# A change to a kernel

A Trainium2 kernel in raw Bass for eight cores. Each change is traced through the code before it is run; then its result is given, and at the end why.

## The inputs

From the reference program:

~~~python
kernel_name = 'mk_prb_d1_jaxref_2048_f175f1'
def setup_inputs(seed: int = 0):
    np.random.seed(seed)
    _w = jnp.asarray
    def _L0_attn_setup():
        import jax, jax.numpy as jnp
        import numpy as np
        D_MODEL = 2048
        D_INNER = 4096
        LN_EPS = 1e-05
        key = jax.random.key(seed)
        k1, k2, k3, k4 = jax.random.split(key, 4)
        B, S = (2, 4096)
        x = jax.random.normal(k1, (B, S, D_MODEL), dtype=jnp.float32)
        gamma = jnp.ones((D_MODEL,), dtype=jnp.float32)
        beta = jnp.zeros((D_MODEL,), dtype=jnp.float32)
        W_in = jax.random.normal(k2, (2 * D_INNER, D_MODEL), dtype=jnp.float32) * 0.02
        W_out = jax.random.normal(k3, (D_MODEL, D_INNER), dtype=jnp.float32) * 0.02
        dt_min, dt_max = (0.001, 0.1)
        dt = jax.random.uniform(k4, (D_INNER,), dtype=jnp.float32) * (dt_max - dt_min) + dt_min
        return {'x': x, 'gamma': gamma, 'beta': beta, 'W_in': W_in, 'W_out': W_out, 'dt': dt}
    _L0_attn_in = _L0_attn_setup()
    def _L0_ffn_setup():
        import jax, jax.numpy as jnp
        import numpy as np
        ZERO_POINT = 128.0
        def _dequant(wq, scale):
            return (wq.astype(jnp.float32) - ZERO_POINT) * scale[:, None]
        key = jax.random.key(seed)
        ks = jax.random.split(key, 7)
        H, I = (2048, 8192)
        B, S = (2, 2048)
        hidden_state = jax.random.normal(ks[0], (B, S, H), dtype=jnp.float32)
        gate_w = jax.random.randint(ks[1], (I, H), 0, 256, dtype=jnp.int32)
        up_w = jax.random.randint(ks[2], (I, H), 0, 256, dtype=jnp.int32)
        down_w = jax.random.randint(ks[3], (H, I), 0, 256, dtype=jnp.int32)
        gate_scale = jax.random.uniform(ks[4], (I,), dtype=jnp.float32) * 0.02
        up_scale = jax.random.uniform(ks[5], (I,), dtype=jnp.float32) * 0.02
        down_scale = jax.random.uniform(ks[6], (H,), dtype=jnp.float32) * 0.02
        return {'hidden_state': hidden_state, 'gate_w': gate_w, 'gate_scale': gate_scale, 'up_w': up_w, 'up_scale': up_scale, 'down_w': down_w, 'down_scale': down_scale}
    _L0_ffn_in = _L0_ffn_setup()
    _d = {
        "L0_attn_x": _L0_attn_in["x"],
        "L0_attn_gamma": _L0_attn_in["gamma"],
        "L0_attn_beta": _L0_attn_in["beta"],
        "L0_attn_W_in": _L0_attn_in["W_in"],
        "L0_attn_W_out": _L0_attn_in["W_out"],
        "L0_attn_dt": _L0_attn_in["dt"],
        "L0_ffn_gate_w": _L0_ffn_in["gate_w"],
        "L0_ffn_gate_scale": _L0_ffn_in["gate_scale"],
        "L0_ffn_up_w": _L0_ffn_in["up_w"],
        "L0_ffn_up_scale": _L0_ffn_in["up_scale"],
        "L0_ffn_down_w": _L0_ffn_in["down_w"],
        "L0_ffn_down_scale": _L0_ffn_in["down_scale"],
    }
    _x0 = _d["L0_attn_x"]
    _d["L0_attn_x"] = jax.random.normal(jax.random.fold_in(jax.random.key(seed), 1), (16, 2048, 2048), dtype=_x0.dtype)
    del _x0
    return _d
~~~

## The kernel

This version passes the check below. Parts that the changes do not touch are left out, as marked.

~~~python
import numpy as np
from contextlib import ExitStack
import concourse.bass as bass
import concourse.mybir as mybir
import concourse.bass_utils as _bu
from concourse.bass_utils import run_bass_kernel_spmd
_orig_run_command = _bu.run_command
def _run_command_ldwopt(argv, **kwargs):
    argv = [a.replace("--enable-ldw-opt=false", "--enable-ldw-opt=true")
            if isinstance(a, str) else a for a in argv]
    return _orig_run_command(argv, **kwargs)
if _bu.run_command is not _run_command_ldwopt:
    _bu.run_command = _run_command_ldwopt
F32 = mybir.dt.float32
BF16 = mybir.dt.bfloat16
I32 = mybir.dt.int32
AF = mybir.ActivationFunctionType
ALU = mybir.AluOpType
AX = mybir.AxisListType
D = 2048
DI = 4096
II = 8192
TPC = 4096
TILE = 1024
NT = TPC // TILE
EPS = 1e-5
H = 512
BANK = {5: 0, 3: 0, 6: 0, 2: 1, 4: 1, 7: 1, 1: 2}
FIRST = (2, 5, 1)
ORDER = (2, 5, 1, 4, 3, 7, 6)
R_W = 7
R_RAW = 3
SEQ = []
# ... lines 34 to 45 left out
NG = len(SEQ)
GI = {g: i for i, g in enumerate(SEQ)}
PROD = []
# ... lines 49 to 59 left out
NM = len(PROD)
STEPS = []
# ... lines 62 to 69 left out
IDX = {pm: i + 1 for i, pm in enumerate(PROD)}
UNITS = [g for g in SEQ if g[0] in "zgpu" or g[2] % 2 == 0]
NU = len(UNITS)
ND = sum(g[0] == "d" for g in UNITS)
D_OF = {u: sum(g[0] == "d" for g in UNITS[:u]) for u in range(NU)}
def loaded(t, u):
    kind, _, hc = UNITS[u]
    return kind == "d" and (t > 1 or (t == 1 and hc < 4))
def stored(t, u):
    kind, _, hc = UNITS[u]
    return kind == "d" and ((t == 0 and hc < 4) or (t == 1 and hc >= 4))
def both_groups(u):
    gi = GI[UNITS[u]]
    return sorted([(gi, m) for m in ORDER] + [(gi + 1, m) for m in ORDER], key=IDX.get)
def slots_of(t):
    out = []
    for u, (kind, n, hc) in enumerate(UNITS):
        gi = GI[(kind, n, hc)]
        for j, m in enumerate(ORDER):
            if loaded(t, u):
                out.append((u, both_groups(u)[2 * j:2 * j + 2], j))
            elif kind in "bd":
                out.append((u, [(gi, m), (gi + 1, m)], j))
            else:
                out.append((u, [(gi, m)], j))
    return sorted(out, key=lambda x: IDX[x[1][0]])
SLOTS = [s + (t,) for t in range(NT) for s in slots_of(t)]
NSLOT = len(SLOTS) // NT
SLOT_OF = {(t,) + pm: (place, h) for _, pms, place, t in SLOTS for h, pm in enumerate(pms)}
FREE, S_BEFORE, V_UPTO, A_UPTO, S_UPTO = [], [], [], [], []
PIECE = {}
# ... lines 101 to 109 left out
    elif _pms[0][1] in (3, 4):
# ... lines 111 to 121 left out
FORMED = [(t, u) for t in range(NT) for u in range(NU) if not loaded(t, u)]
F_OF = {tu: f for f, tu in enumerate(FORMED)}
U_SLOTS = {}
for _n, _s in enumerate(SLOTS):
    U_SLOTS.setdefault((_s[3], _s[0]), []).append(_n)
U_FIRST = {tu: min(ns) for tu, ns in U_SLOTS.items()}
U_LAST = {tu: max(ns) for tu, ns in U_SLOTS.items()}
INT_UPTO = []
# ... lines 130 to 133 left out
def counts(kinds):
    out, n = [], 0
    for g in SEQ:
        n += g[0] in kinds
        out.append(n)
    return out
N_AC = counts("zgpu")
N_L = counts("bd")
N_D = counts("d")
N_ZP = counts("zp")
N_O = counts("gubd")
N_GU = counts("gu")
N_G = counts("g")
FIRST_LOAD = {}
for _n, _s in enumerate(SLOTS):
    if loaded(_s[3], _s[0]):
        FIRST_LOAD.setdefault(_s[3], _n)
def upto(table, G):
    t, gi = divmod(G, NG)
    return table[-1] * t + table[gi]
def kind_of(G):
    return SEQ[G % NG][0]
def mdone(G, m):
    t, gi = divmod(G, NG)
    return t * NM + IDX[(gi, m)]
def build():
    nc = bass.Bass("TRN2", target_bir_lowering=False)
    x_td = nc.dram_tensor("x_td", [TPC, D], F32, kind="ExternalInput")
    x_dt = nc.dram_tensor("x_dt", [D, TILE], F32, kind="ExternalInput")
    x_ln = nc.dram_tensor("x_ln", [NT - 1, 32, 128, 512], F32, kind="ExternalInput")
    w_a = nc.dram_tensor("w_a", [32, 128, 4096], F32, kind="ExternalInput")
    w_b = nc.dram_tensor("w_b", [16, 128, 4096], F32, kind="ExternalInput")
    w_c = nc.dram_tensor("w_c", [64, 128, 4096], I32, kind="ExternalInput")
    w_d = nc.dram_tensor("w_d", [32, 128, 4096], I32, kind="ExternalInput")
    gamma_pm = nc.dram_tensor("gamma_pm", [128, 16], F32, kind="ExternalInput")
    beta_pm = nc.dram_tensor("beta_pm", [128, 16], F32, kind="ExternalInput")
    sg_pm = nc.dram_tensor("sg_pm", [128, 64], F32, kind="ExternalInput")
    su_pm = nc.dram_tensor("su_pm", [128, 64], F32, kind="ExternalInput")
    sd_pm = nc.dram_tensor("sd_pm", [128, 16], F32, kind="ExternalInput")
    dt_pm = nc.dram_tensor("dt_pm", [128, 32], F32, kind="ExternalInput")
    out_dt = nc.dram_tensor("out_dt", [D, TPC], F32, kind="ExternalOutput")
    w_scr = nc.dram_tensor("w_scr", [ND, 128, 14, H], BF16)
    x_scr = nc.dram_tensor("x_scr", [NT, 2, 4, 128, 4096], BF16)
    base_scr = nc.dram_tensor("base_scr", [NT, 16, 128, TILE], F32)
    rows_scr = nc.dram_tensor("rows_scr", [NT, 4, 3, 2, 128], F32)
    st = ExitStack()
    with st:
        def sem(name):
            return st.enter_context(nc.semaphore(name))
        def sems(name, n):
            return [sem(f"{name}{j}") for j in range(n)]
        def sb(name, shape, dt_):
            return st.enter_context(nc.sbuf_tensor(name, shape, dt_))
# ... lines 187 to 199 left out
        a_rs = sem("a_rs")
# ... lines 201 to 206 left out
        g_stg = sem("g_stg")
        g_base = sem("g_base")
# ... lines 209 to 227 left out
        s_x = sems("s_x", 4)
        v_xs = sem("v_xs")
        s_base = sems("s_base", 8)
        s_ost = sems("s_ost", 8)
        a_s2 = sem("a_s2")
        a_s5 = sem("a_s5")
        v_u = sem("v_u")
        g_u = sem("g_u")
        v_v = sem("v_v")
        a_v = sem("a_v")
        a_y2 = sem("a_y2")
        a_x2 = sem("a_x2")
        v_y2 = sem("v_y2")
        v_x2 = sem("v_x2")
        v_y3 = sem("v_y3")
        v_x3 = sem("v_x3")
        g_a = sem("g_a")
        a_sg = sem("a_sg")
        v_clip = sem("v_clip")
# ... lines 247 to 251 left out
        suc = sb("suc", [128, 64], F32)
        sdc = sb("sdc", [128, 16], F32)
        dtw = sb("dtw", [128, 32], F32)
        dts = sb("dts", [128, 4], F32)
        X = sb("X", [128, 7 * 4096], BF16)
        acc = sb("acc", [128, 16 * TILE], F32)
        hop = sb("hop", [128, 4 * 7 * H], BF16)
        W = sb("W", [128, R_W * 1024], BF16)
        raw = sb("raw", [128, R_RAW * 4096], BF16)
        T = sb("T", [128, 4 * H], F32)
        sgb = sb("sgb", [128, 4 * H], BF16)
        LN = sb("LN", [128, 2304], F32)
        psx = st.enter_context(nc.psum_tensor("psx", [128, H], F32))
        ps = [st.enter_context(nc.psum_tensor(f"ps{s}", [128, 3 * H], F32)) for s in range(2)]
        ln_row = LN[:, 0:768]
        ln_x = LN[:, 768:1280]
        ln_n = LN[:, 1280:1792]
        ln_o = [LN[:, 1792:2048].bitcast(BF16), LN[:, 2048:2304].bitcast(BF16)]
        st_buf = LN[:, 768:1792]
        bst = LN[:, 1792:1984]
        mv = LN[:, 1984:2000]
        st3 = LN[:, 2000:2024]
        ve = LN[:, 2024:2032]
        nt_ = LN[:, 2032:2040]
        def xt_chunk(c):
            src = X[:, c * 4096:(c + 1) * 4096] if c < 7 else hop[:, 0:4096]
            return src.bitcast(F32)
        x2t = [hop[:, 0:4096].bitcast(F32), hop[:, 4096:8192].bitcast(F32)]
        rs_row = hop[:, 10240:14336].bitcast(F32)
        stage = [LN[:, 512:768].bitcast(BF16), LN[:, 2048:2304].bitcast(BF16)]
        mup = LN[0:96, 0:512].bitcast(BF16)
        mu96 = sgb[:, 1024:1792]
        frac = LN[:, 2040:2041].bitcast(BF16)[:, 0:1]
        ident = sgb[:, 512:640]
        ones = sgb[:, 640:768]
        sp3 = [sgb[:, 768 + 32 * i:768 + 32 * i + 24] for i in range(3)]
        rem = sgb[:, 864:912].bitcast(F32)
        dsp = [sgb[:, 912 + 2 * i:914 + 2 * i] for i in range(3)]
        row_t = LN[0:24, 2048:2176]
        ident_n = LN[:, 0:64].bitcast(BF16)
        ones_n = LN[:, 64:128].bitcast(BF16)
        sp3_n = [LN[:, 128 + 16 * i:144 + 16 * i].bitcast(BF16)[:, 0:24] for i in range(3)]
        rem_n = LN[:, 176:200]
        def srow(r, h):
            j = 2 * r + h
            return ps[j // 3][:, (j % 3) * H:(j % 3 + 1) * H]
        def half(buf, h):
            return buf.rearrange("p (k n) -> p k n", k=2)[:, :, h * H:(h + 1) * H]
        def piece0(i):
            return i // 4, i // 2 % 2, i % 2
        def both(row):
            return row.unsqueeze(1).broadcast_to([128, 2, H])
        XB = (2, 6, 7, 5)
        def xsum(m, c):
            return 4 * (1, 4, 3, 7, 6).index(m) + c + 1
        def xop(m, kt, n=1):
            return X[:, (m - 1) * 4096 + kt * H:(m - 1) * 4096 + (kt + n) * H]
        def hopm(q, m):
            o = (q * 7 + m - 1) * H
            return hop[:, o:o + H]
        def bank(G, m):
            b = BANK[m]
            return ps[G % 2][:, b * H:(b + 1) * H]
        def tmp(G, j):
            o = ((G % 2) * 2 + j) * H
            return T[:, o:o + H]
        def accq(hc, r, c):
            o = (hc + 8 * r) * TILE + c * H
            return acc[:, o:o + H]
        def blk4(j):
            return sgb[:, j * H:(j + 1) * H]
        def wslot(N):
            place = SLOTS[N][2]
            return W[:, place * 1024:(place + 1) * 1024]
        def rawb(f, b):
            o = (f % R_RAW) * 4096 + b * 1024
            return raw[:, o:o + 1024]
        def pair_of(G):
            return upto(N_GU, G) - (kind_of(G) in "gu")
        def pe(e):
# ... lines 332 to 355 left out
            def turn_rows(t):
                e.wait_ge(g_id, 2 * t + 4)
                e.wait_ge(v_sp, t + 2)
                for i in range(3):
                    mm = e.matmul(psx[0:24, 0:128], sp3_n[i], ident_n, start=(i == 0), stop=(i == 2),
                                  skip_group_check=True)
                mm.then_inc(p_rows, 1)
            for t in range(NT):
                for gi, m, k0, k1 in STEPS:
                    kind, n, hc = SEQ[gi]
                    G = NG * t + gi
# ... lines 367 to 396 left out
                    elif m == 1 and G >= 2:
                        e.wait_ge(v_v, G - 1)
                    elif m == 4:
                        e.wait_ge(a_s2, G + 1)
                    elif m == 3 and kind in "zgpu":
                        e.wait_ge(v_u, upto(N_AC, G))
                    elif m == 3:
                        e.wait_ge(a_s5, upto(N_L, G))
                    elif m == 7 and kind in "zp":
                        e.wait_ge(a_y2, upto(N_ZP, G))
                    elif m == 7:
                        e.wait_ge(v_y2, upto(N_O, G))
                    elif m == 6 and kind in "zp":
                        e.wait_ge(a_x2, upto(N_ZP, G))
                    elif m == 6:
                        e.wait_ge(v_x2, upto(N_O, G))
                    w0 = ring * 1024 + part * H
                    if t == 0 and kind == "b" and n == 0 and m in (4, 3):
# ... lines 415 to 425 left out
        def sp(e):
# ... lines 427 to 434 left out
            def store_rows(t):
                e.wait_ge(a_rows, t)
                for r in range(3):
                    e.dma_start(rows_scr[t][:, r].rearrange("s h n -> h s n"),
                                row_t[r * 8:(r + 1) * 8, :]).then_inc(s_rows, 16)
            def store_piece(i):
                kp, k2, h = piece0(i)
                e.wait_ge(g_stg, i + 1)
                e.dma_start(x_scr[0, 1][2 * k2 + h][:, kp * H:(kp + 1) * H], stage[i % 2]).then_inc(s_stg[i % 2], 16)
            for i in range(16):
                store_piece(i)
            def store_slot(N):
                u, pms, place, _ = SLOTS[N]
                e.wait_ge(v_fill, V_UPTO[N])
                e.wait_ge(a_fill, A_UPTO[N])
                i, j = (both_groups(u).index(pm) for pm in pms)
                e.dma_start(w_scr[D_OF[u]][:, i:j + 1:j - i],
                            wslot(N).rearrange("p (h n) -> p h n", h=2)).then_inc(s_wst[place], 16)
            def load_slot(N):
                u, pms, place, _ = SLOTS[N]
                e.wait_ge(p_m, FREE[N])
                if S_BEFORE[N]:
                    e.wait_ge(s_wst[place], 16 * S_BEFORE[N])
                i = both_groups(u).index(pms[0])
                e.dma_start(wslot(N).rearrange("p (h n) -> p h n", h=2),
                            w_scr[D_OF[u]][:, i:i + 2]).then_inc(s_wl[place], 16)
            X_AT = {(1, 2): 0, (1, 1): 1, (1, 3): 2, (2, 2): 3, (3, 2): 4, (3, 1): 5, (4, 2): 6, (4, 1): 7}
            def load_x(t, which, last, i):
                j = (0, 3, 2, 1)[i // 2]
                m, k = XB[j], i % 2
                e.wait_ge(p_m, mdone(last, m))
                e.dma_start(xop(m, 4 * k, 4), x_scr[t, which][j][:, k * 2048:(k + 1) * 2048]).then_inc(s_x[j], 16)
            def store_out(t, hc):
                e.wait_ge(g_a, 2 * upto(N_L, NG * t + GI[("d", 7, hc)]))
                for r in range(2):
                    k = hc + 8 * r
                    e.dma_start(out_dt[k * 128:(k + 1) * 128, t * TILE:(t + 1) * TILE],
                                acc[:, k * TILE:(k + 1) * TILE]).then_inc(s_ost[hc], 16)
            def load_base(t, hc):
                e.wait_ge(s_ost[hc], 32 * t)
                for r in range(2):
                    k = hc + 8 * r
                    e.dma_start(acc[:, k * TILE:(k + 1) * TILE], base_scr[t, k]).then_inc(s_base[hc], 16)
            def load_stat(t, i):
                if i:
                    e.wait_ge(v_bst, 32 * (t + 1) + 2 * i)
                r0 = (t + 1) * TILE + (i // 2) * 128
                e.dma_start(st_buf, x_td[r0:r0 + 128, (i % 2) * 1024:(i % 2 + 1) * 1024]).then_inc(s_st, 16)
            def load_ln(t, c):
                LU = 32 * t + c
                e.wait_ge(s_lb, 32 * LU)
                if c % 8 == 0:
                    e.wait_ge(g_n2, LU)
                    e.dma_start(ln_row, rows_scr[t + 1, c // 8].rearrange("r h n -> (r h n)")
                                .partition_broadcast(128)).then_inc(s_lnx, 16)
                e.dma_start(ln_x, x_ln[t, c]).then_inc(s_lnx, 16)
            def store_ln(t, c, which):
                sbk, kp = divmod(c, 8)
                e.wait_ge(a_lo[which], 32 * t + c + 1)
                o = kp * H + sbk * 128
                e.dma_start(x_scr[t + 1, which][:, :, o:o + 128].rearrange("j p n -> p j n"),
                            ln_o[which].rearrange("p (j n) -> p j n", j=4)).then_inc(s_lo[which], 16)
            def store_base(t, c):
                sbk, kp = divmod(c, 8)
                e.wait_ge(g_lb, 32 * t + c + 1)
                dst = base_scr[t + 1].rearrange("(k2 k) p (h s n) -> k p k2 h s n", k2=2, h=2, s=4)
                src = ln_x.rearrange("p (k h n) -> p k h n", k=2, h=2)
                for k2 in range(2):
                    e.dma_start(dst[kp, :, k2, :, sbk, :], src[:, k2]).then_inc(s_lb, 16)
            def gi_of(kind, n):
                return 2 * n + (kind == "g")
            nxt_st = nxt_ld = 0
            for t in range(NT):
                more = t + 1 < NT
                for i, (gi, m) in enumerate(PROD):
                    kind, n, hc = SEQ[gi]
                    while nxt_ld < len(SLOTS) and FREE[nxt_ld] <= NM * t + i:
                        u, _, _, tl = SLOTS[nxt_ld]
                        if loaded(tl, u):
                            if nxt_ld == FIRST_LOAD[tl]:
                                for r in range(R_W):
                                    e.wait_ge(s_wst[r], 16 * max(S_UPTO[x] for x in range(tl * NSLOT)
                                                                 if SLOTS[x][2] == r))
                            load_slot(nxt_ld)
                        nxt_ld += 1
                    while nxt_st < len(SLOTS) and FREE[nxt_st] + 3 <= NM * t + i:
                        u, _, _, tl = SLOTS[nxt_st]
                        if stored(tl, u):
                            store_slot(nxt_st)
                        nxt_st += 1
                    if t == 0 and i < 16:
                        store_piece(16 + i)
                    if kind == "b" and n == 3 and (hc, m) in X_AT:
                        if t == 0 and (hc, m) == (1, 2):
                            for j in range(2):
                                e.wait_ge(s_stg[j], 16 * 16)
                        load_x(t, 1, NG * t + GI[("g", 15, 0)], X_AT[hc, m])
                    elif kind == "d" and n == 7 and more and (hc, m) in X_AT:
                        if (hc, m) == (1, 2):
                            e.wait_ge(s_lo[0], 16 * 32 * (t + 1))
                            e.wait_ge(s_lo[1], 16 * 32 * (t + 1))
# ... lines 536 to 570 left out
        def pool(e):
            def load_raw(f):
                t, u = FORMED[f]
                kind, n, hc = UNITS[u]
                if f >= R_RAW:
                    tp, up = FORMED[f - R_RAW]
                    e.wait_ge(v_fill, V_UPTO[U_LAST[tp, up]])
                    e.wait_ge(a_fill, A_UPTO[U_LAST[tp, up]])
                if kind in "zg":
                    src = w_a[2 * n + (kind == "g")]
                elif kind in "pu":
                    src = w_c[2 * n + (kind == "u")]
                elif kind == "b":
                    src = w_b[4 * n + hc // 2]
                else:
                    src = w_d[4 * n + hc // 2]
                r = f % R_RAW
                e.dma_start(raw[:, r * 4096:(r + 1) * 4096], src).then_inc(s_raw[r], 16)
            def identity(n, to, ones):
                e.memset(ones, 1.0).then_inc(g_id, 1)
                e.wait_ge(g_id, 2 * n + 1)
                e.affine_select(to, ones, [[-1, 128]], ALU.is_equal, 0.0, base=0,
                                channel_multiplier=1).then_inc(g_id, 1)
# ... lines 594 to 598 left out
            def ln_part1(t, c):
                LU = 32 * t + c
# ... lines 601 to 607 left out
                e.wait_ge(g_sub, LU + 1)
                e.tensor_tensor(n2, n2, rs.unsqueeze(1).broadcast_to([128, 2, 256]), ALU.mult).then_inc(g_n1, 1)
                e.wait_ge(g_n1, LU + 1)
                e.tensor_tensor(ln_x, ln_x, ln_n, ALU.add).then_inc(g_lb, 1)
            def ln_part2(t, c):
                LU = 32 * t + c
                n2 = ln_n.rearrange("p (k n) -> p k n", k=2)
                e.wait_ge(a_lo[1], LU + 1)
                e.tensor_tensor(n2, n2, ln_row[:, 512:768].unsqueeze(1).broadcast_to([128, 2, 256]),
                                ALU.mult).then_inc(g_n2, 1)
            def start_piece(i):
                kp, k2, h = piece0(i)
                x = acc[:, (kp + 8 * k2) * TILE + h * H:(kp + 8 * k2) * TILE + (h + 1) * H]
                e.wait_ge(a_rs, 4)
                e.wait_ge(v_sub, 2 * kp + h + 1)
                if i >= 2:
                    e.wait_ge(s_stg[i % 2], 16 * (i // 2))
                e.tensor_tensor(stage[i % 2], x, rs_row[:, h * H:(h + 1) * H], ALU.mult).then_inc(g_stg, 1)
                e.wait_ge(v_xr, 2 * kp + h + 1)
                e.wait_ge(g_stg, i + 1)
                e.tensor_tensor(x, x, rs_row[:, TILE + h * H:TILE + (h + 1) * H], ALU.mult).then_inc(g_base, 1)
            for i in range(16):
                start_piece(i)
            nxt = R_RAW
            for t in range(NT):
                more = t + 1 < NT
                for i, (gi, m) in enumerate(PROD):
                    kind, n, hc = SEQ[gi]
                    G = NG * t + gi
                    while nxt < len(FORMED):
                        tp, up = FORMED[nxt - R_RAW]
                        if FREE[U_LAST[tp, up]] + 2 > NM * t + i:
                            break
                        if (kind, n) in (("b", 3), ("d", 7)) and hc < 3 and UNITS[FORMED[nxt][1]][0] in "zgpu":
                            break
                        load_raw(nxt)
                        nxt += 1
                    if t == 0 and i < 16:
                        start_piece(16 + i)
                    if m == 3 and kind == "z" and n == 12 and more:
                        if t == 0:
                            e.wait_ge(p_m, mdone(GI[("b", 0, 7)], 3))
                        identity(t + 1, ident_n, ones_n)
                    elif m == 2 and kind == "p" and more and n:
                        ln_part1(t, n)
                    elif m == 2 and kind == "u" and more and n == 0:
                        ln_part1(t, 0)
                        ln_part2(t, 0)
                    elif m == 2 and kind == "u" and more:
                        ln_part2(t, n)
                    elif m == 5 and kind in "bd":
                        e.wait_ge(a_s5, upto(N_L, G))
                        e.tensor_tensor(tmp(G, 0), tmp(G, 0), tmp(G, 1), ALU.add).then_inc(g_u, 1)
                    elif m in (7, 6) and kind in "bd":
                        if kind == "b":
                            e.wait_ge(v_v, G + 1)
                            v0 = v1 = tmp(G, 1)
                        else:
                            e.wait_ge(a_v, 2 * upto(N_D, G))
                            v0, v1 = tmp(G, 0), tmp(G, 1)
                        if m == 7:
                            e.wait_ge(v_y3, G + 1)
                            a, v = accq(hc, 0, 0), v0
                        else:
                            e.wait_ge(v_x3, G + 1)
                            a, v = accq(hc, 1, 1), v1
                        e.tensor_tensor(a, a, v, ALU.add).then_inc(g_a, 1)
        def act(e):
            e.dma_start(dtw[:, :], dt_pm[:, :]).then_inc(s_dtl, 16)
            for c in range(1, 8, 2):
                e.dma_start(xt_chunk(c), x_td[c * 128:(c + 1) * 128, :]).then_inc(s_xt[c], 16)
            e.wait_ge(v_dt, 2)
            e.activation(dtw[:, :], dtw[:, :], AF.Exp, bias=dts[:, 2:3], scale=-1.0).then_inc(a_dt, 1)
            def root(n):
                e.wait_ge(v_var, n + 1)
                t3 = st3[:, 8:16] if n % 2 == 0 else st3[:, 16:24]
                e.activation(t3, ve[:, :], AF.Sqrt).then_inc(a_sqrt, 1)
            root(0)
            root(1)
            e.wait_ge(s_cst, 80)
            e.wait_ge(p_rows, 1)
            for one in range(2):
                for h in range(2):
                    o = one * TILE + h * H
                    e.activation(rs_row[:, o:o + H], srow(1, h), AF.Copy, bias=float(one)).then_inc(a_rs, 1)
            for kp in range(8):
                for h in range(2):
                    e.wait_ge(v_xr, 2 * kp + h + 1)
                    for k2 in range(2):
                        k = kp + 8 * k2
                        o = k2 * TILE + h * H
                        e.activation(xop(XB[2 * k2 + h], kp), x2t[kp % 2][:, o:o + H], AF.Identity,
                                     bias=bet[:, k:k + 1], scale=gam[:, k:k + 1]).then_inc(a_aff, 1)
                if kp in (1, 3):
                    h = kp // 2
                    e.wait_ge(p_mu, h + 1)
                    e.activation(mup[:, h * H:(h + 1) * H], psx[0:96, :], AF.Copy).then_inc(a_mu, 1)
            def ln_cast(t, c):
                LU = 32 * t + c
                e.wait_ge(g_n1, LU + 1)
                if LU:
                    e.wait_ge(s_lo[1], 16 * LU)
                e.activation(ln_o[1], ln_n, AF.Copy).then_inc(a_lo[1], 1)
            def ln_affine(t, c):
                LU = 32 * t + c
                e.wait_ge(g_n2, LU + 1)
                if LU:
                    e.wait_ge(s_lo[0], 16 * LU)
                for k2 in range(2):
                    k = c % 8 + 8 * k2
                    ins = e.activation(ln_o[0][:, k2 * 256:(k2 + 1) * 256], ln_n[:, k2 * 256:(k2 + 1) * 256],
                                       AF.Identity, bias=bet[:, k:k + 1], scale=gam[:, k:k + 1])
                ins.then_inc(a_lo[0], 1)
            nf = 0
            nc_ = 0
            def a_fills(upto_m):
                nonlocal nf
                while nf < len(SLOTS) and FREE[nf] <= upto_m:
                    u, pms, _, t = SLOTS[nf]
                    if not loaded(t, u) and pms[0][1] in (3, 4):
                        piece(nf, t, u, pms[0][1])
                    nf += 1
            def piece(N, t, u, m):
                f = F_OF[(t, u)]
                e.wait_ge(s_raw[f % R_RAW], 16 * (f // R_RAW + 1))
                if FREE[N]:
                    e.wait_ge(p_m, FREE[N])
                if S_BEFORE[N]:
                    e.wait_ge(s_wst[SLOTS[N][2]], 16 * S_BEFORE[N])
                src = rawb(f, 0 if m == 3 else 3)
                dst = wslot(N)
                if UNITS[u][0] in "zgb":
                    e.activation(dst, src, AF.Copy).then_inc(a_fill, 1)
                else:
                    e.wait_ge(a_conv, 2 * INT_UPTO[f])
                    e.activation(dst, src, AF.Copy, bias=-128.0 if m == 3 else 128.0).then_inc(a_fill, 1)
            def conv(upto_m):
                nonlocal nc_
                while nc_ < len(FORMED):
                    t, u = FORMED[nc_]
                    if FREE[U_FIRST[t, u]] - 1 > upto_m:
                        break
                    if UNITS[u][0] in "pud":
                        e.wait_ge(s_raw[nc_ % R_RAW], 16 * (nc_ // R_RAW + 1))
                        for b in (3, 1):
                            e.activation(rawb(nc_, b), rawb(nc_, b), AF.Copy, bias=-256.0).then_inc(a_conv, 1)
                    nc_ += 1
            for t in range(NT):
                for i, (gi, m) in enumerate(PROD):
                    kind, n, hc = SEQ[gi]
                    G = NG * t + gi
                    P = pair_of(G) if kind in "zgpu" else 0
                    s0 = 1.0 if kind == "z" else sgc[:, n:n + 1]
                    s1 = 1.0 if kind == "z" else sgc[:, n + 32:n + 33]
                    sd0, sd1 = sdc[:, hc:hc + 1], sdc[:, hc + 8:hc + 9]
                    if m == 2:
                        if G >= 2 and kind_of(G - 2) in "gu":
                            e.wait_ge(v_h, 7 * upto(N_GU, G - 2))
                        elif G >= 2 and kind_of(G - 2) in "bd":
                            e.wait_ge(g_a, 2 * upto(N_L, G - 2))
                        elif G >= 2:
                            e.wait_ge(a_sg, 2 * upto(N_ZP, G - 2))
                        e.wait_ge(p_m, mdone(G, 2))
                        e.activation(tmp(G, 0), bank(G, 2), AF.Copy).then_inc(a_s2, 1)
                    elif m == 5 and kind in "bd":
                        e.wait_ge(p_m, mdone(G, 5))
                        e.activation(tmp(G, 1), bank(G, 5), AF.Copy).then_inc(a_s5, 1)
                    elif m == 7 and kind == "d":
                        e.wait_ge(v_v, G + 1)
                        e.activation(tmp(G, 0), tmp(G, 1), AF.Copy, scale=sd0).then_inc(a_v, 1)
                        e.wait_ge(a_v, 2 * upto(N_D, G) - 1)
                        e.activation(tmp(G, 1), tmp(G, 1), AF.Copy, scale=sd1).then_inc(a_v, 1)
                    elif m == 4 and kind in "zp":
                        e.wait_ge(v_h, 7 * P)
                        e.wait_ge(p_m, mdone(G, 4))
                        e.activation(blk4(1), bank(G, 4), AF.Silu, scale=s1).then_inc(a_y2, 1)
                    elif m == 3 and kind in "zp":
                        e.wait_ge(p_m, mdone(G, 3))
                        e.activation(blk4(0), bank(G, 3), AF.Silu, scale=s0).then_inc(a_x2, 1)
                    elif m == 7 and kind in "zp":
                        e.wait_ge(v_y3, G + 1)
                        e.activation(blk4(3), tmp(G, 1), AF.Silu, scale=s0).then_inc(a_sg, 1)
                    elif m == 6 and kind in "zp":
                        e.wait_ge(v_x3, G + 1)
                        e.activation(blk4(2), tmp(G, 0), AF.Silu, scale=s1).then_inc(a_sg, 1)
                    elif kind == "g" and m in (4, 3, 7, 6):
                        if m == 4:
                            e.wait_ge(v_y2, upto(N_O, G))
                            buf = hopm(n % 4, 7)
                        elif m == 3:
                            e.wait_ge(v_x2, upto(N_O, G))
                            buf = hopm(n % 4, 6)
                        elif m == 7:
                            e.wait_ge(v_clip, 2 * upto(N_G, G) - 1)
                            buf = tmp(G, 1)
                        else:
                            e.wait_ge(v_clip, 2 * upto(N_G, G))
                            buf = tmp(G, 0)
                        e.activation(buf, buf, AF.Silu).then_inc(a_sc, 1)
                    if kind == "g" and m == 3 and n in (12, 13) and t + 1 < NT:
                        root(2 * (t + 1) + n - 12)
                    elif kind == "z" and m == 1 and n == 15 and t + 1 < NT:
                        e.wait_ge(p_rows, t + 2)
                        e.activation(row_t, psx[0:24, 0:128], AF.Copy).then_inc(a_rows, 1)
                    elif kind == "p" and m == 3 and n and t + 1 < NT:
                        ln_cast(t, n)
                    elif kind == "u" and m == 3 and t + 1 < NT:
                        if n == 0:
                            ln_cast(t, 0)
                        ln_affine(t, n)
                    conv(NM * t + i)
                    a_fills(NM * t + i)
        def dve(e):
            def newton(rsb, veb):
                e.reciprocal(rsb, rsb)
                e.drain()
                e.tensor_mul(nt_[:, :], rsb, rsb)
                e.drain()
                e.tensor_mul(nt_[:, :], nt_[:, :], veb)
                e.drain()
                e.tensor_scalar(nt_[:, :], nt_[:, :], -0.5, 1.5, ALU.mult, ALU.add)
                e.drain()
                e.tensor_mul(rsb, rsb, nt_[:, :])
                e.drain()
# ... lines 832 to 834 left out
            def stats1(n):
                e.wait_ge(v_bst, 32 * (n + 1))
                for c in range(8):
                    e.bn_aggr(mv[:, 2 * c:2 * c + 2], bst[:, c * 24:(c + 1) * 24])
                e.drain()
                e.tensor_scalar(ve[:, :], var, EPS, None, ALU.add).then_inc(v_var, 1)
            def stats2(n):
                e.wait_ge(a_sqrt, 2 * n + 1)
                newton(rs_, ve[:, :])
                e.tensor_mul(ve[:, :], rs_, rs_)
                e.drain()
                e.tensor_mul(ve[:, :], ve[:, :], var)
                e.drain()
                e.tensor_scalar(ve[:, :], ve[:, :], EPS, None, ALU.add).then_inc(v_var, 1)
            def stats3(n):
                e.wait_ge(a_sqrt, 2 * n + 2)
                newton(r2_, ve[:, :])
                e.tensor_copy(mu_, mean)
            def split(parts, left, src):
                e.drain()
                e.tensor_copy(parts[0], src)
                e.drain()
                e.tensor_tensor(left, src, parts[0], ALU.subtract)
                e.drain()
                e.tensor_copy(parts[1], left)
                e.drain()
                e.tensor_tensor(left, left, parts[1], ALU.subtract)
                e.drain()
                return e.tensor_copy(parts[2], left)
# ... lines 864 to 892 left out
            nfill = 0
            def fills(upto_m):
                nonlocal nfill
                while nfill < len(SLOTS) and FREE[nfill] <= upto_m:
                    u, pms, _, t = SLOTS[nfill]
                    if not loaded(t, u) and pms[0][1] not in (3, 4):
                        piece(nfill, t, u, pms[0][1])
                    nfill += 1
            def piece(N, t, u, m):
# ... lines 902 to 906 left out
                if FREE[N]:
                    e.wait_ge(p_m, FREE[N])
                if S_BEFORE[N]:
                    e.wait_ge(s_wst[SLOTS[N][2]], 16 * S_BEFORE[N])
                b11, b12, b21, b22 = (rawb(f, b) for b in range(4))
                dst = wslot(N)
                if m == 1:
                    e.tensor_tensor(dst, b11, b22, ALU.add).then_inc(v_fill, 1)
                elif m == 2:
                    e.tensor_tensor(dst, b21, b22, ALU.add).then_inc(v_fill, 1)
                elif m == 5:
                    e.tensor_tensor(dst, b11, b12, ALU.add).then_inc(v_fill, 1)
                elif m == 6:
                    e.tensor_tensor(dst, b21, b11, ALU.subtract).then_inc(v_fill, 1)
# ... lines 921 to 923 left out
            for kp in range(8):
                e.wait_ge(s_xd[kp], 32)
                xk = acc.rearrange("p (k2 k n) -> p k2 k n", k2=2, k=8)[:, :, kp, :]
                for h in range(2):
                    xh = xk[:, :, h * H:(h + 1) * H]
                    e.tensor_tensor(xh, xh, both(srow(0, h)), ALU.subtract).then_inc(v_sub, 1)
                if kp >= 2:
                    e.wait_ge(a_aff, 4 * (kp - 1))
                for h in range(2):
                    e.wait_ge(v_sub, 2 * kp + h + 1)
                    e.tensor_tensor(half(x2t[kp % 2], h), xk[:, :, h * H:(h + 1) * H], both(srow(2, h)),
                                    ALU.mult).then_inc(v_xr, 1)
            def x_sum(s, j):
                m, c = (1, 4, 3, 7, 6)[j // 4], j % 4
                def x(op):
                    return xop(op, 2 * c, 2)
# ... lines 940 to 948 left out
                if m == 1:
                    e.tensor_tensor(x(1), x(2), x(5), ALU.add).then_inc(v_xs, 1)
                elif m == 4:
                    e.tensor_tensor(x(4), x(7), x(2), ALU.subtract).then_inc(v_xs, 1)
                elif m == 3:
                    e.tensor_tensor(x(3), x(6), x(5), ALU.subtract).then_inc(v_xs, 1)
                elif m == 7:
                    e.wait_ge(v_xs, 20 * s + xsum(4, c))
                    e.tensor_tensor(x(7), x(7), x(5), ALU.add).then_inc(v_xs, 1)
                else:
                    e.wait_ge(v_xs, 20 * s + xsum(3, c))
                    e.tensor_tensor(x(6), x(2), x(6), ALU.add).then_inc(v_xs, 1)
            fills(0)
            for j in range(20):
                x_sum(0, j)
            def take(kind, col, a, p):
                if kind == "b":
                    return e.tensor_tensor(a, p, a, ALU.add)
                return e.scalar_tensor_tensor(a, p, sdc[:, col:col + 1], a, ALU.mult, ALU.add)
            def stat(t, i):
                c, hf = divmod(i, 2)
                e.wait_ge(s_st, 16 * (16 * t + i + 1))
                for j in range(2):
                    o = (c * 4 + 2 * hf + j) * 6
                    e.bn_stats(bst[:, o:o + 6], st_buf[:, j * 512:(j + 1) * 512]).then_inc(v_bst, 1)
            for t in range(NT):
                more = t + 1 < NT
                for i, (gi, m) in enumerate(PROD):
                    kind, n, hc = SEQ[gi]
                    G = NG * t + gi
# ... lines 979 to 982 left out
                    A, B = tmp(G, 0), tmp(G, 1)
                    if kind in "bd":
                        a11, a12, a21, a22 = (accq(hc, r, c) for r in range(2) for c in range(2))
                        L = upto(N_L, G)
                        if kind == "b" and n == 0 and m == 2:
                            if t:
                                e.wait_ge(s_base[hc], 32 * t)
                            else:
                                e.wait_ge(g_base, 4 * (hc + 1))
                        if m == 4:
                            e.wait_ge(p_m, mdone(G, 4))
                            take(kind, hc + 8, a21, bank(G, 4)).then_inc(v_y2, 1)
                        elif m == 3:
# ... lines 996 to 998 left out
                            e.wait_ge(p_m, mdone(G, 1))
                            e.tensor_tensor(B, bank(G, 1), A, ALU.subtract).then_inc(v_v, 1)
                        elif m == 7:
                            if L > 8:
                                e.wait_ge(g_a, 2 * (L - 8) - 1)
                            e.wait_ge(p_m, mdone(G, 7))
                            take(kind, hc, a11, bank(G, 7)).then_inc(v_y3, 1)
                        elif m == 6:
                            if L > 8:
                                e.wait_ge(g_a, 2 * (L - 8))
                            e.wait_ge(p_m, mdone(G, 6))
                            take(kind, hc + 8, a22, bank(G, 6)).then_inc(v_x3, 1)
# ... lines 1011 to 1014 left out
                    P = pair_of(G)
                    q = n % 4
                    c0 = 4 * (upto(N_G, G) - 1)
                    h0 = 7 * P
                    z12, z21, z22, z11 = (blk4(j) for j in range(4))
# ... lines 1020 to 1026 left out
                    if m == 5:
                        e.wait_ge(a_s2, G + 1)
                        e.wait_ge(p_m, mdone(G, 5))
                        e.tensor_tensor(A, bank(G, 5), A, ALU.add).then_inc(v_u, 1)
                    elif m == 1:
                        e.wait_ge(v_u, upto(N_AC, G))
                        e.wait_ge(p_m, mdone(G, 1))
                        e.tensor_tensor(A, bank(G, 1), A, ALU.subtract).then_inc(v_v, 1)
                    elif m == 4:
                        if kind == "g":
                            if t == 0 and n == 2:
                                e.wait_ge(g_base, 32)
                            e.wait_ge(p_m, mdone(G, 4))
                            e.tensor_scalar(h21, bank(G, 4), 15.0, -15.0, ALU.min, ALU.max).then_inc(v_y2, 1)
                        elif kind == "u":
                            e.wait_ge(a_y2, P + 1)
                            e.wait_ge(p_m, mdone(G, 4))
                            e.scalar_tensor_tensor(h21, bank(G, 4), w1, z21, ALU.mult, ALU.mult).then_inc(v_y2, 1)
                    elif m == 3:
                        if kind == "g":
                            e.wait_ge(p_m, mdone(G, 3))
                            e.tensor_scalar(h12, bank(G, 3), 15.0, -15.0, ALU.min, ALU.max).then_inc(v_x2, 1)
                        elif kind == "u":
                            e.wait_ge(a_x2, P + 1)
                            e.wait_ge(p_m, mdone(G, 3))
                            e.scalar_tensor_tensor(h12, bank(G, 3), w0, z12, ALU.mult, ALU.mult).then_inc(v_x2, 1)
                    elif m == 7:
                        e.wait_ge(v_v, G + 1)
                        e.wait_ge(p_m, mdone(G, 7))
                        e.tensor_tensor(B, bank(G, 7), A, ALU.add).then_inc(v_y3, 1)
                        if kind == "g":
                            e.wait_ge(v_y3, G + 1)
# ... lines 1059 to 1065 left out
                            e.wait_ge(a_sg, 2 * P + 1)
                            e.scalar_tensor_tensor(h11, B, w0, z11, ALU.mult, ALU.mult).then_inc(v_h, 1)
                        elif kind == "u":
                            e.wait_ge(v_y3, G + 1)
                            e.wait_ge(a_sg, 2 * P + 1)
                            e.scalar_tensor_tensor(h11, B, w0, z11, ALU.mult, ALU.mult).then_inc(v_h, 1)
                    elif m == 6:
                        e.wait_ge(p_m, mdone(G, 6))
                        e.tensor_tensor(A, bank(G, 6), A, ALU.add).then_inc(v_x3, 1)
                        if kind == "g":
                            e.wait_ge(v_x3, G + 1)
                            e.tensor_scalar(A, A, 15.0, -15.0, ALU.min, ALU.max).then_inc(v_clip, 1)
                            e.wait_ge(a_sc, c0 + 4)
                            e.wait_ge(a_sg, 2 * P + 2)
                            e.scalar_tensor_tensor(h22, A, w1, z22, ALU.mult, ALU.mult).then_inc(v_h, 1)
                        elif kind == "u":
                            e.wait_ge(v_x3, G + 1)
                            e.wait_ge(a_sg, 2 * P + 2)
                            e.scalar_tensor_tensor(h22, A, w1, z22, ALU.mult, ALU.mult).then_inc(v_h, 1)
                        if kind in "gu":
                            e.wait_ge(v_h, h0 + 2)
                            e.tensor_tensor(hopm(q, 1), h11, h22, ALU.add).then_inc(v_h, 1)
                            e.tensor_tensor(hopm(q, 4), h21, h11, ALU.subtract).then_inc(v_h, 1)
                            e.tensor_tensor(hopm(q, 3), h12, h22, ALU.subtract).then_inc(v_h, 1)
                            e.wait_ge(v_h, h0 + 4)
                            e.tensor_tensor(h21, h21, h22, ALU.add).then_inc(v_h, 1)
                            e.wait_ge(v_h, h0 + 5)
                            e.tensor_tensor(h12, h11, h12, ALU.add).then_inc(v_h, 1)
                    if kind == "g" and m == 1 and 4 <= n < 12 and more:
                        stat(t, 2 * n - 8)
# ... lines 1096 to 1113 left out
_CACHE = {}
def _pairs(w, m_half, k_half, kts):
    rows, cols = w.shape
    a = w.reshape(2, m_half // 128, 128, 2, k_half // (128 * kts), kts, 128)
    return np.ascontiguousarray(a.transpose(1, 4, 6, 0, 3, 5, 2))
# ... lines 1119 to 1131 left out
    def two_rows(a):
        hc, ne = a.shape[:2]
        a = a.reshape(hc // 2, 2, ne, 128, 4, 512).transpose(2, 0, 3, 4, 1, 5)
        return np.ascontiguousarray(a).reshape(ne * hc // 2, 128, 4096)
    def cols(v):
        return np.ascontiguousarray(np.asarray(v, f32).reshape(-1, 128).T)
# ... lines 1138 to 1160 left out
def kernel(**inputs):
    in_maps = _prep(inputs)
    if "nc" not in _CACHE:
        _CACHE["nc"] = build()
    res = run_bass_kernel_spmd(_CACHE["nc"], in_maps, core_ids=list(range(8)))
    parts = []
    for c in range(8):
        o = np.asarray(res.results[c]["out_dt"], np.float32)
        parts.append(np.ascontiguousarray(o.T).reshape(2, 2048, 2048))
    return np.concatenate(parts, axis=0)
~~~

## The check

Each version is built for the chip and then run in the instruction-level simulator with its race detector on. The run must end, and the outputs must be finite and agree with the reference within bounds. A version can fail by a data race, a semaphore race, a deadlock, NaN or inf, wrong values, a read of memory that it has not written, or a refusal by the build. The simulator fills memory that was never written with NaN and refuses most reads of bytes that still belong to an earlier tile.

## Change 1, to the kernel above

~~~diff
--- before.py
+++ after.py
@@ -234,7 +234,6 @@
         v_u = sem("v_u")
         g_u = sem("g_u")
         v_v = sem("v_v")
-        a_v = sem("a_v")
         a_y2 = sem("a_y2")
         a_x2 = sem("a_x2")
         v_y2 = sem("v_y2")
@@ -277,7 +276,7 @@
             src = X[:, c * 4096:(c + 1) * 4096] if c < 7 else hop[:, 0:4096]
             return src.bitcast(F32)
         x2t = [hop[:, 0:4096].bitcast(F32), hop[:, 4096:8192].bitcast(F32)]
-        rs_row = hop[:, 10240:14336].bitcast(F32)
+        rs_row = [hop[:, 12288:14336].bitcast(F32), LN[:, 768:1792]]
         stage = [LN[:, 512:768].bitcast(BF16), LN[:, 2048:2304].bitcast(BF16)]
         mup = LN[0:96, 0:512].bitcast(BF16)
         mu96 = sgb[:, 1024:1792]
@@ -478,6 +477,8 @@
             def load_stat(t, i):
                 if i:
                     e.wait_ge(v_bst, 32 * (t + 1) + 2 * i)
+                elif t == 0:
+                    e.wait_ge(g_base, 32)
                 r0 = (t + 1) * TILE + (i // 2) * 128
                 e.dma_start(st_buf, x_td[r0:r0 + 128, (i % 2) * 1024:(i % 2 + 1) * 1024]).then_inc(s_st, 16)
             def load_ln(t, c):
@@ -522,8 +523,8 @@
                         if stored(tl, u):
                             store_slot(nxt_st)
                         nxt_st += 1
-                    if t == 0 and i < 16:
-                        store_piece(16 + i)
+                    if t == 0 and i < 32 and i % 2:
+                        store_piece(16 + i // 2)
                     if kind == "b" and n == 3 and (hc, m) in X_AT:
                         if t == 0 and (hc, m) == (1, 2):
                             for j in range(2):
@@ -622,10 +623,10 @@
                 e.wait_ge(v_sub, 2 * kp + h + 1)
                 if i >= 2:
                     e.wait_ge(s_stg[i % 2], 16 * (i // 2))
-                e.tensor_tensor(stage[i % 2], x, rs_row[:, h * H:(h + 1) * H], ALU.mult).then_inc(g_stg, 1)
+                e.tensor_tensor(stage[i % 2], x, rs_row[0][:, h * H:(h + 1) * H], ALU.mult).then_inc(g_stg, 1)
                 e.wait_ge(v_xr, 2 * kp + h + 1)
                 e.wait_ge(g_stg, i + 1)
-                e.tensor_tensor(x, x, rs_row[:, TILE + h * H:TILE + (h + 1) * H], ALU.mult).then_inc(g_base, 1)
+                e.tensor_tensor(x, x, rs_row[1][:, h * H:(h + 1) * H], ALU.mult).then_inc(g_base, 1)
             for i in range(16):
                 start_piece(i)
             nxt = R_RAW
@@ -642,8 +643,8 @@
                             break
                         load_raw(nxt)
                         nxt += 1
-                    if t == 0 and i < 16:
-                        start_piece(16 + i)
+                    if t == 0 and i < 32 and i % 2 == 0:
+                        start_piece(16 + i // 2)
                     if m == 3 and kind == "z" and n == 12 and more:
                         if t == 0:
                             e.wait_ge(p_m, mdone(GI[("b", 0, 7)], 3))
@@ -659,19 +660,18 @@
                         e.wait_ge(a_s5, upto(N_L, G))
                         e.tensor_tensor(tmp(G, 0), tmp(G, 0), tmp(G, 1), ALU.add).then_inc(g_u, 1)
                     elif m in (7, 6) and kind in "bd":
-                        if kind == "b":
-                            e.wait_ge(v_v, G + 1)
-                            v0 = v1 = tmp(G, 1)
-                        else:
-                            e.wait_ge(a_v, 2 * upto(N_D, G))
-                            v0, v1 = tmp(G, 0), tmp(G, 1)
                         if m == 7:
                             e.wait_ge(v_y3, G + 1)
-                            a, v = accq(hc, 0, 0), v0
+                            a, col = accq(hc, 0, 0), hc
                         else:
                             e.wait_ge(v_x3, G + 1)
-                            a, v = accq(hc, 1, 1), v1
-                        e.tensor_tensor(a, a, v, ALU.add).then_inc(g_a, 1)
+                            a, col = accq(hc, 1, 1), hc + 8
+                        e.wait_ge(v_v, G + 1)
+                        if kind == "b":
+                            e.tensor_tensor(a, a, tmp(G, 1), ALU.add).then_inc(g_a, 1)
+                        else:
+                            e.scalar_tensor_tensor(a, tmp(G, 1), sdc[:, col:col + 1], a, ALU.mult,
+                                                   ALU.add).then_inc(g_a, 1)
         def act(e):
             e.dma_start(dtw[:, :], dt_pm[:, :]).then_inc(s_dtl, 16)
             for c in range(1, 8, 2):
@@ -688,8 +688,7 @@
             e.wait_ge(p_rows, 1)
             for one in range(2):
                 for h in range(2):
-                    o = one * TILE + h * H
-                    e.activation(rs_row[:, o:o + H], srow(1, h), AF.Copy, bias=float(one)).then_inc(a_rs, 1)
+                    e.activation(rs_row[one][:, h * H:(h + 1) * H], srow(1, h), AF.Copy, bias=float(one)).then_inc(a_rs, 1)
             for kp in range(8):
                 for h in range(2):
                     e.wait_ge(v_xr, 2 * kp + h + 1)
@@ -745,7 +744,7 @@
                 nonlocal nc_
                 while nc_ < len(FORMED):
                     t, u = FORMED[nc_]
-                    if FREE[U_FIRST[t, u]] - 1 > upto_m:
+                    if FREE[U_FIRST[t, u]] - 6 > upto_m:
                         break
                     if UNITS[u][0] in "pud":
                         e.wait_ge(s_raw[nc_ % R_RAW], 16 * (nc_ // R_RAW + 1))
@@ -759,24 +758,20 @@
                     P = pair_of(G) if kind in "zgpu" else 0
                     s0 = 1.0 if kind == "z" else sgc[:, n:n + 1]
                     s1 = 1.0 if kind == "z" else sgc[:, n + 32:n + 33]
-                    sd0, sd1 = sdc[:, hc:hc + 1], sdc[:, hc + 8:hc + 9]
                     if m == 2:
                         if G >= 2 and kind_of(G - 2) in "gu":
                             e.wait_ge(v_h, 7 * upto(N_GU, G - 2))
                         elif G >= 2 and kind_of(G - 2) in "bd":
-                            e.wait_ge(g_a, 2 * upto(N_L, G - 2))
+                            e.wait_ge(v_v, G - 1)
                         elif G >= 2:
                             e.wait_ge(a_sg, 2 * upto(N_ZP, G - 2))
                         e.wait_ge(p_m, mdone(G, 2))
                         e.activation(tmp(G, 0), bank(G, 2), AF.Copy).then_inc(a_s2, 1)
                     elif m == 5 and kind in "bd":
+                        if G >= 2 and kind_of(G - 2) in "bd":
+                            e.wait_ge(g_a, 2 * upto(N_L, G - 2))
                         e.wait_ge(p_m, mdone(G, 5))
                         e.activation(tmp(G, 1), bank(G, 5), AF.Copy).then_inc(a_s5, 1)
-                    elif m == 7 and kind == "d":
-                        e.wait_ge(v_v, G + 1)
-                        e.activation(tmp(G, 0), tmp(G, 1), AF.Copy, scale=sd0).then_inc(a_v, 1)
-                        e.wait_ge(a_v, 2 * upto(N_D, G) - 1)
-                        e.activation(tmp(G, 1), tmp(G, 1), AF.Copy, scale=sd1).then_inc(a_v, 1)
                     elif m == 4 and kind in "zp":
                         e.wait_ge(v_h, 7 * P)
                         e.wait_ge(p_m, mdone(G, 4))
@@ -816,7 +811,8 @@
                             ln_cast(t, 0)
                         ln_affine(t, n)
                     conv(NM * t + i)
-                    a_fills(NM * t + i)
+                    if kind in "zgpu" or m not in (2, 5):
+                        a_fills(NM * t + i)
         def dve(e):
             def newton(rsb, veb):
                 e.reciprocal(rsb, rsb)
@@ -1034,7 +1030,7 @@
                         e.tensor_tensor(A, bank(G, 1), A, ALU.subtract).then_inc(v_v, 1)
                     elif m == 4:
                         if kind == "g":
-                            if t == 0 and n == 2:
+                            if t == 0 and n == 3:
                                 e.wait_ge(g_base, 32)
                             e.wait_ge(p_m, mdone(G, 4))
                             e.tensor_scalar(h21, bank(G, 4), 15.0, -15.0, ALU.min, ALU.max).then_inc(v_y2, 1)
~~~

### Trace

**Step 1. The hunks in order.**
- Semaphore `a_v` is removed.
- `rs_row` becomes two tiles, `hop[:, 12288:14336]` and `LN[:, 768:1792]`, each 1024 fp32.
- `load_stat(0, 0)` gains a wait on `g_base` 32.
- SP's late `store_piece` calls go to odd i below 32. Pool's `start_piece` calls go to even i.
- Pool's reads of `rs_row` and ACT's writes of it are re-indexed.
- Pool's m 7/6 work: for d, `scalar_tensor_tensor` with `sdc` replaces the add of a tile that ACT had scaled.
- ACT's `conv` runs 6 products ahead instead of 1.
- ACT's m 2 wait after a bd group changes from `g_a` to `v_v`. A `g_a` wait is added at bd m 5. The d scalings at m 7 are gone.
- `a_fills` is skipped at bd m 2 and m 5.
- DVE's `g_base` wait moves from g n=2 to g n=3.

**Step 2. Does `rs_row[0]` meet a hop write?** `hopm(q, m)` starts at (7q+m-1)·512. Column 12288 is block 24, which is q=3, m=4. The tile covers blocks 24 to 27, q=3, m=4..7. The old tile began at block 20, q=2, m=7. The first overlapping writes now come at n=3, and g's m 4 writes `h21` (block 27) behind `e.wait_ge(g_base, 32)`. `x2t` ends at 8192. The moved wait closes this.

**Step 3. `rs_row[1]` on LN 768:1792.** It shares bytes with `st_buf`, `ln_x` and `ln_n`. `bst` begins at 1792, and `stage` uses 512:768 and 2048:2304, so neither overlaps. ACT writes it, and Pool reads it after `a_rs` 4. The first statistic DMA waits for `g_base` 32, and `stat` consumes from g n=4 on. Where SP calls `load_stat(0, 0)` is left out, so nothing more can be settled about its place.

**Step 4. Start pieces at half pace.** Pool does piece 16+i/2 at even i and reaches piece 31 at i=30. Piece 31 waits for `s_stg[1]` at 16·15, which is store 29, and SP issues that at i=27. Store 31 comes at i=31 and waits for `g_stg` 32. SP at i=27 needs only `g_stg` 30, which Pool supplies at i=26. No cycle appears in these lines. DVE meets its `g_base` wait only at g n=3, beyond i=31.

**Step 5. Pool's new operand `sdc`.** Who orders its DMA before Pool? ACT waits for `s_cst` 80, five increments of 16, before it writes `rs_row`, and Pool waits for `a_rs` 4 in `start_piece`. The chain holds if those five loads include `sdc`; they are left out. All operands are in SBUF, so Pool's ban from PSUM is respected. Whether Pool accepts this opcode is not stated by the Trainium skill, so some doubt about the build stays.

**Step 6. `conv` six earlier.** It waits for `s_raw` of its own f. That load waits for `v_fill` and `a_fill` of unit f-3. For seven-product units, f-3's last slot lies 11 products before f's first, more than 6+2. ACT has therefore issued the fills that the load needs. The skipped `a_fills` calls run at the next m that is not 2 or 5. No missing increment shows.

**Step 7. A of a bd group.** A is `tmp(G,0)`. ACT writes it at m 2, Pool adds B at m 5, and DVE reads it at m 3 with `v_v`. With the d scalings gone, nobody reads it later. `v_v` counts one per group of every kind, so `e.wait_ge(v_v, G - 1)` covers group G-2. A is safe.

**Step 8. B of a bd group, followed by bd.** Pool reads `tmp(G,1)` at m 7 and m 6, ending with `g_a` at 2·`upto(N_L, G)`. In bd group G+2, ACT writes B at m 5 behind the new `g_a` wait. That case is safe.

**Step 9. B of a bd group, followed by a z, g, p or u group.** Here the first writer of B is DVE at m 7:
`e.wait_ge(v_v, G + 1)`, `e.wait_ge(p_m, mdone(G, 7))`, `e.tensor_tensor(B, bank(G, 7), A, ALU.add)`.
Previously ACT's m 2 in this group waited for `g_a` of G-2, and DVE inherited that through `a_s2`. Now ACT waits there only for `v_v`, and the added `g_a` wait sits under `kind in "bd"`. Is there another path from Pool's `g_a` to DVE?

From the counts, there are eight bd groups for every four n. Take b hc=7 as group G-2, then g n=4 as G-1 and z n=5 as G. Both G-2 and G use the same T half.

- `g_u`: Pool increments it only at bd m 5. The last such increment belongs to G-2 itself and precedes Pool's m 7 and m 6 reads in Pool's order.
- `v_v` of G-2: DVE raises it when it has written B, before Pool reads B.
- `a_s2` of z and g: ACT waits for `v_v` and `p_m`.
- `v_u` and `v_v` of z and g come from DVE, and `a_y2` and `a_x2` from ACT behind `v_h` and `p_m`. None of them waits for Pool.
- Outside `turn_rows`, PE's printed waits name `v_v`, `a_s2`, `v_u`, `a_s5`, `a_y2`, `v_y2`, `a_x2` and `v_x2`. None of these is Pool's.
- `g_a` in DVE appears under bd with L > 8, and refers to groups eight back.
- `s_raw` of a DMA that Pool issues: issue says nothing about completion of earlier Pool arithmetic, and these loads are mostly issued ahead of the reads anyway.

So B's overwrite at z n=5 m 7 is unordered with Pool's m 6 read for b hc=7.

**Step 10. Is it masked elsewhere?** After a d run with a further tile to come, ACT's `ln_cast` in p n=4 waits for `g_n1`. Pool raises that after the last m 6 read, and u n=5's m 2 then carries it to DVE through `a_s2`. That masks p n=5. For g n=4 followed by z n=5, no `ln_part` runs, and the same holds for z n=0, g n=0 at a tile change. For the first group after the run (g n=4, G-2 = hc 6), `g_u` of hc 7 may cover it, if PROD finishes hc 6 first. PROD is left out, but the z case does not need it. Lines 979-982, 1020-1026 and parts of PE are left out too, and an unseen wait there could close the gap; the printed ones do not.

**Step 11. Other removed waits.** The removal of `a_v` takes away ACT's write of both T tiles in d. Pool's replacement waits for `v_y3` or `v_x3`, and for `v_v`, which orders DVE's write of B before the read. The arithmetic equals the old sum.

**Step 12. Weighing.** The missing write-after-read order on `tmp(G,1)`, between Pool's last bd read and DVE's m 7 write two groups later, is a property of the waits and holds on every schedule, even if Pool usually wins in time. A race detector that goes by ordering should report it in tile 0. Refusal of Pool's opcode would be met earlier but is only possible. The forecast is a data race.

Verdict before the run: it fails with a data race (chance of passing: 23 in 100).

### Result

The version was refused by the build.

~~~text
ValueError: I-83895: Engine Pool is invalid for TensorScalarPtr instruction. Must be DVE. A scalar_tensor_tensor runs only on the Vector engine (DVE), and the compiler refuses the program. Use nc.vector.scalar_tensor_tensor
  line 1160, in kernel: _CACHE["nc"] = build()
  line 1108, in build: blk.gpsimd(pool)
  line 673, in pool: e.scalar_tensor_tensor(a, tmp(G, 1), sdc[:, col:col + 1], a, ALU.mult,
~~~

## Trying a fix

The build stops at line 673: Pool is invalid for `TensorScalarPtr`, and `scalar_tensor_tensor` must run on DVE. Step 5 left that opcode open. The change set it off by replacing ACT's two d scalings with this call. A repair can scale by `sdc` in a form Pool has: `tensor_tensor` with a broadcast operand (here a column), as `ln_part1` does with `rs`, then the old add. That keeps ACT free of the scalings. The m 7 product goes to `tmp(G, 0)`, the m 6 product in place to `tmp(G, 1)`, with a semaphore between multiply and add. A is then read until `g_a` 2L-1 in d, so ACT's m 2 needs that count there. The same wait carries step 9's fault: with G-2 in bd and G a z or g group, nothing printed orders DVE's m 7 write of B after Pool's reads. The full `g_a` count at m 2 closes it.

~~~diff
--- before.py
+++ after.py
@@ -235,4 +235,5 @@
         g_u = sem("g_u")
         v_v = sem("v_v")
+        g_sc = sem("g_sc")
         a_y2 = sem("a_y2")
         a_x2 = sem("a_x2")
@@ -671,6 +672,9 @@
                             e.tensor_tensor(a, a, tmp(G, 1), ALU.add).then_inc(g_a, 1)
                         else:
-                            e.scalar_tensor_tensor(a, tmp(G, 1), sdc[:, col:col + 1], a, ALU.mult,
-                                                   ALU.add).then_inc(g_a, 1)
+                            v = tmp(G, 0) if m == 7 else tmp(G, 1)
+                            e.tensor_tensor(v, tmp(G, 1), sdc[:, col:col + 1].broadcast_to([128, H]),
+                                            ALU.mult).then_inc(g_sc, 1)
+                            e.wait_ge(g_sc, 2 * upto(N_D, G) - (m == 7))
+                            e.tensor_tensor(a, a, v, ALU.add).then_inc(g_a, 1)
         def act(e):
             e.dma_start(dtw[:, :], dt_pm[:, :]).then_inc(s_dtl, 16)
@@ -762,6 +766,10 @@
                         if G >= 2 and kind_of(G - 2) in "gu":
                             e.wait_ge(v_h, 7 * upto(N_GU, G - 2))
+                        elif G >= 2 and kind_of(G - 2) == "b" and kind == "b":
+                            e.wait_ge(v_v, G - 1)
+                        elif G >= 2 and kind_of(G - 2) == "d" and kind == "d":
+                            e.wait_ge(g_a, 2 * upto(N_L, G - 2) - 1)
                         elif G >= 2 and kind_of(G - 2) in "bd":
-                            e.wait_ge(v_v, G - 1)
+                            e.wait_ge(g_a, 2 * upto(N_L, G - 2))
                         elif G >= 2:
                             e.wait_ge(a_sg, 2 * upto(N_ZP, G - 2))
~~~

Pool now issues only `tensor_tensor`, with A overwritten after `v_v` and both products read after `g_sc`. ACT's m 2 again carries Pool's last reads to DVE through `a_s2`. The new semaphore replaces `a_v`, so the total is unchanged. Risks left are the broadcast of a [128, 1] column, the load of `sdc` behind `s_cst` 80, and the omitted place of `load_stat(0, 0)` against `g_base` 32. They weigh less than the closed faults. Chance of passing: 76 in 100.

The patched version passed the check.

The run confirms that the build accepts the broadcast multiply on Pool and that the check finds no race; the patched version was not run on a chip. The patch cures the refusal. No run tested its m 2 wait alone, so the race of step 9 stays unproven. The forecast's "Pool now issues only `tensor_tensor`" is too wide: `identity` still issues `memset` and `affine_select`. So is "ACT's m 2 again carries Pool's last reads to DVE": for b after b and d after d that wait is shorter, and the `g_a` wait at m 5 covers the last reads of B. Given up are the fused operation and the early `v_v` wait at m 2, except where G-2 and G are both b groups.

## Why change 1 failed

The rule comes from the message: this fused form runs on the Vector engine alone, and the builder refuses it when `pool` is traced, before any simulation. That both tensors and `sdc` lie in SBUF does not help, since the message objects to the engine. Before the change these lines were protected because ACT applied the scale and Pool ran only a plain add on the accumulator.

The trace in hindsight. Step 5 met the deciding line and left it open: "some doubt about the build stays". Step 12 saw that a refusal would be met earlier, but ranked it below the race as "only possible", and so forecast the wrong failure. The printed code gave a warning, though no proof: every other `scalar_tensor_tensor` stands in `dve`, while Pool's printed compute is `tensor_tensor`, `memset` and `affine_select`. Knowing the builder's engine rule would have settled it.

Step 9's race on `tmp(G, 1)` was not run, because no program was built. By the printed waits it looks real: for b hc=7, g n=4, z n=5, nothing printed orders Pool's last read before DVE's m 7 write. The patched version has that order, since its ACT m 2 wait for `g_a` at `2 * upto(N_L, G - 2)` applies when G-2 is b or d and G is z, g, p or u. Step 12's statement that the detector should report the race in tile 0 assumed that the build would succeed.

To carry over. When a change moves arithmetic to another engine, check first that the engine accepts that instruction form, before tracing semaphores. A fused `scalar_tensor_tensor` is refused on Pool even where a plain `tensor_tensor` on the same tiles is accepted.
